# A change to a kernel

A Trainium2 kernel in raw Bass. Each change is traced through the code before it is run; then its result is given, and at the end why.

## The inputs

From the reference program:

~~~python
kernel_name = 'mk_adaln_attn_ffn_d1_seqx_r8_5a3939'
~~~

The reference program's inputs, by name, type and shape:

~~~text
x: float32 [32, 32, 512]
itok_B_0_30: int32 [32]
itok_B_0_7: int32 [32]
L0_cond_weights: float32 [32, 32, 32]
L0_attn_wq: float32 [512, 512]
L0_attn_wk: float32 [512, 512]
L0_attn_wv: float32 [512, 512]
L0_attn_wo: float32 [512, 512]
L0_cond2_W: float32 [512, 512]
L0_cond2_Wr: float32 [8, 512]
L0_cond2_A: float32 [8, 16, 512]
L0_cond2_B: float32 [8, 512, 16]
L0_ffn_up: float32 [16, 32, 128]
L0_ffn_down: float32 [16, 128, 32]
L0_ffn_perm: int32 [512]
~~~

## The kernel

This version passes the check below. Parts that the changes do not touch are left out, as marked.

~~~python
from contextlib import ExitStack
import numpy as np
import concourse.bass as bass
from concourse import mybir
F32 = mybir.dt.float32
F32R = mybir.dt.float32r
I32 = mybir.dt.int32
U32 = mybir.dt.uint32
ALU = mybir.AluOpType
ACT = mybir.ActivationFunctionType
AX_X = mybir.AxisListType.X
P = 128
B, T, D = 32, 32, 512
NH, HD = 32, 16
E, R = 8, 16
FH, FD, FM = 16, 32, 128
LANG_BIAS, SCALING = 5.0, 2.0
KC = D // P
TILES = B * T // P
BT = P // T
GT = 2
G = TILES // GT
N = GT * P
HC = P // HD
XS = 3
MASKED = -1.0e30
NEVER = -3.0e38
_AT = {}
_W = 0
# ... lines 30 to 33 left out
CW = _W
# ... lines 35 to 37 left out
    def put(name, v):
        c[:, _AT[name][0]:_AT[name][1]] = v
# ... lines 40 to 54 left out
def build(nc, x, subj, lang, wcond, wq, wk, wv, wo, w2, wr, wa, wb, up, down, perm, consts, cols, out):
    ctx = ExitStack()
    with ctx:
        def sb(name, shape, dt=F32):
            return ctx.enter_context(nc.sbuf_tensor(name, shape, dt))
        def sem(name):
            return ctx.enter_context(nc.semaphore(name))
        WT = {n: sb(f"{n}T", [P, 2, KC, D], F32R) for n in ("wq", "wk", "wv", "wo", "w2")}
# ... lines 63 to 68 left out
        cst = sb("cst", [P, CW])
# ... lines 70 to 81 left out
        y2 = sb("y2", [P, 2, KC, N], F32R)
# ... lines 83 to 86 left out
        permc = sb("permc", [P, KC], I32)
        raw_q = pbd[:, :, :, :, :].rearrange("p a b c d -> p (a b c d)").rearrange("p (c k) -> p c k", c=KC)
# ... lines 89 to 100 left out
        def attn_out(g):
            return y2 if g + 1 < G else xc
        def pT(i):
            return pr[:, (i - 1) % 5, :, :]
# ... lines 105 to 110 left out
        def cut(*shape):
            n = int(np.prod(shape))
            v = small[:, _s[0]:_s[0] + n]
            _s[0] += n
            return v if len(shape) == 1 else v.rearrange("p (a b) -> p a b", a=shape[0])
# ... lines 116 to 118 left out
        permf = cut(KC)
# ... lines 120 to 124 left out
        def con(name):
            return cst[:, _AT[name][0]:_AT[name][1]]
        ident = con("ident")
        rings = {r: [ctx.enter_context(nc.psum_tensor(f"ps_{r}{i}", [P, 512], F32)) for i in range(2)]
# ... lines 129 to 131 left out
        def A(g, k):
            return "A", 8 * g + k
        def S_scores(g, i):
            return "S", 4 * g + 2 * max(0, g - 1) + i
        def S_down(g, h):
            return "S", 4 * min(g + 2, G) + 2 * g + h
        def C(g, k):
            return "C", NPREP - D_PREP + 10 * g + k
        PREP = {"wq": 0, "wk": 4, "wv": 8, "w2": 12, "wo": 16, "b": 20, "a": 21, "r": 22}
        NPREP = 23
        def prep(name, k=0):
            n = PREP[name] + k
            return "DC"[n // 2 % 2], n // 4 * 2 + n % 2
        D_PREP = sum(n // 2 % 2 == 0 for n in range(NPREP))
        def Dd(g, k):
            return "D", D_PREP + 12 * g + k
        COND, Q, K_, V = 0, 2, 4, 6
        PV, WO, XT, LR, LH, LT, GTR = 0, 2, 4, 6, 7, 8, 9
        W_, UP, UN = 0, 2, 10
        def bank(item):
            r, n = item
            return rings[r][n % 2]
        def wait_free(eng, item):
            r, n = item
            if n >= 2:
                eng.wait_ge(free[r][n % 2], n // 2)
        def wait_full(eng, item):
            r, n = item
            eng.wait_ge(full[r][n % 2], n // 2 + 1)
        def wait_read(eng, item):
            r, n = item
            eng.wait_ge(free[r][n % 2], n // 2 + 1)
        def wait_prep(eng, name, n=4):
            wait_read(eng, prep(name, n - 1))
        def wait_scored(eng, n):
            if n % 2:
                wait_full(eng, S_scores(n // 8, n // 2 % 4))
            else:
                eng.wait_ge(scored, n // 2 + 1)
        def wait_pv(eng, n):
            tile, c = n // 4, n % 4
            if c == 3:
                wait_full(eng, C(tile // GT, PV + tile % GT))
            else:
                eng.wait_ge(pv_done, 3 * tile + c + 1)
        def wait_down(eng, g, c):
            if c % 2:
                wait_full(eng, S_down(g, c // 2))
            else:
                eng.wait_ge(downed, 2 * g + c // 2 + 1)
        def s_full(item):
            return full[item[0]][item[1] % 2]
        def s_free(item):
            return free[item[0]][item[1] % 2]
        d_x = [sem(f"d_x{g}") for g in range(G)]
        d_cst, d_cols, d_ids, d_permc = sem("d_cst"), sem("d_cols"), sem("d_ids"), sem("d_permc")
        d_w = {n: sem(f"d_{n}") for n in ("wq", "wk", "wv", "wo", "w2")}
        d_lora, d_up, d_dn, d_wg = sem("d_lora"), sem("d_up"), sem("d_dn"), [sem(f"d_wg{g}") for g in range(G)]
        d_out = [sem(f"d_out{g}") for g in range(G)]
        idx_ready, permf_ready = sem("idx_ready"), sem("permf_ready")
        setup = sem("setup")
        wbd_ready = sem("wbd_ready")
        vz_zero = sem("vz_zero")
        prep_hi = sem("prep_hi")
        pick_ready, unperm_ready, up_hi, up_ready = sem("pick_ready"), sem("unperm_ready"), sem("up_hi"), sem("up_ready")
        xc_hi = sem("xc_hi")
        rot_shuf, rot_sin, roped = sem("rot_shuf"), sem("rot_sin"), sem("roped")
        kbd_v, kbd_p, scored = sem("kbd_v"), sem("kbd_p"), sem("scored")
        maxed, shifted, exped = sem("maxed"), sem("shifted"), sem("exped")
        summed, recip, normed, turned = sem("summed"), sem("recip"), sem("normed"), sem("turned")
        pbd_v, pbd_a, pv_done = sem("pbd_v"), sem("pbd_a"), sem("pv_done")
        o_hi = sem("o_hi")
        x1_hi = sem("x1_hi")
        gstep, gex_ready = sem("gstep"), sem("gex_ready")
        gap, gexp = sem("gap"), sem("gexp")
        hg_hi, hg_ready = sem("hg_hi"), sem("hg_ready")
        x2_hi = sem("x2_hi")
        downed = sem("downed")
        y_hi = sem("y_hi")
        x_d = x.rearrange("(g t b) c d -> g (b c) t d", g=G, t=GT)
        out_d = out.rearrange("(g t b) c d -> g (b c) t d", g=G, t=GT)
        w_d = {"wq": wq, "wk": wk, "wv": wv, "wo": wo}
        block = ctx.enter_context(nc.Block())
        @block.sync
        def _(sp):
            def load_x(g):
                sp.dma_start(xs[:, g % XS, :, :], x_d[g]).then_inc(d_x[g], 16)
            def load_w(name, dst):
                sp.dma_start(dst, w_d[name].rearrange("(c p) k -> p c k", p=P)).then_inc(d_w[name], 16)
            with nc.allow_non_contiguous_dma(reason="512 indices, once"):
                sp.dma_start(permc[:, :], perm.rearrange("(c p) -> p c", p=P)).then_inc(d_permc, 16)
            sp.dma_start(cst[:, :], consts).then_inc(d_cst, 16)
            load_w("wq", raw_q)
            load_x(0)
            sp.wait_ge(d_wg[0], 16 * GT)
            load_w("wk", raw_k)
            load_w("wv", raw_v)
            sp.dma_start(colidx, cols.partition_broadcast(P)).then_inc(d_cols, 16)
            load_w("wo", raw_o)
            wait_prep(sp, "wq")
            sp.dma_start(raw_a, wa.rearrange("e r d -> (e r) d")).then_inc(d_lora, 16)
            for c in range(KC):
                sp.dma_start(raw_b[:, c, :, :], wb[:, P * c:P * c + P, :].rearrange("e p r -> p e r")
                             ).then_inc(d_lora, 16)
            sp.dma_start(raw_r[0:E, :], wr).then_inc(d_lora, 16)
            sp.dma_start(raw_p, perm.partition_broadcast(P)).then_inc(d_lora, 16)
            for j in range(4):
                sp.dma_start(raw_up[FD * j:FD * j + FD, :, :],
                             up.rearrange("(c j) d m -> j d c m", j=4)[j]).then_inc(d_up, 16)
            sp.dma_start(dn[:, :, :], down.rearrange("h m d -> m h d")).then_inc(d_dn, 16)
            wait_prep(sp, "wo")
            load_x(1)
            load_x(2)
            for g in range(G):
                for t in range(GT):
                    wait_read(sp, Dd(g, UN + t))
                    if g == G - 1:
                        sp.dma_start(out_d[g, :, t, :], xs[:, g % XS, t, :]).then_inc(d_out[g], 16)
                if g < G - 1:
                    sp.dma_start(out_d[g], xs[:, g % XS, :, :]).then_inc(d_out[g], 16)
                if g + XS < G:
                    sp.wait_ge(d_out[g], 16)
                    load_x(g + XS)
            for g in range(G):
                sp.wait_ge(d_out[g], 16 * GT if g == G - 1 else 16)
        @block.gpsimd
        def _(pool):
            pool.memset(vz[:, :, :, :], 0.0).then_inc(vz_zero, 1)
            pool.wait_ge(idx_ready, 1)
            for t in range(TILES):
                pool.indirect_dma_start(out=wg[:, t, :], out_offset=None,
                                        in_=wcond.rearrange("s c d -> (s c) d"),
                                        in_offset=bass.IndirectOffsetOnAxis(ap=idx[:, t:t + 1], axis=0)
                                        ).then_inc(d_wg[t // GT], 16)
            pool.wait_ge(d_permc, 16)
            wait_prep(pool, "wk")
            for c in range(KC):
                pool.indirect_dma_start(out=raw_w2[:, c, :], out_offset=None, in_=w2,
                                        in_offset=bass.IndirectOffsetOnAxis(
                                            ap=permc[:, c:c + 1].bitcast(U32), axis=0)
                                        ).then_inc(d_w["w2"], 16)
            def rope(g, i):
                n = 4 * g + i
                dst = (qr, kr)[i // 2][:, 2 * (i % 2):2 * (i % 2) + 2, :].rearrange("p c (b d) -> p (c b) d", d=T)
                rv = rot[:, :, :].rearrange("p c (b d) -> p (c b) d", d=T)
                pool.wait_ge(rot_shuf, n + 1)
                pool.tensor_tensor(rv, rv, con("sin").unsqueeze(1).to_broadcast([P, 2 * N // T, T]),
                                   ALU.mult).then_inc(rot_sin, 1)
                pool.wait_ge(rot_sin, n + 1)
                wait_read(pool, A(g, (Q, K_)[i // 2] + i % 2))
                pool.tensor_tensor(dst, dst, rv, ALU.add).then_inc(roped, 1)
            def k_blocks(g, t, c):
                n = 8 * g + 4 * t + c
                if n == 1:
                    pool.wait_ge(up_ready, 4)
                pool.wait_ge(roped, 4 * g + (4 if c >= 2 else 3))
                if n >= KC:
                    wait_scored(pool, n - KC)
                kv = kr[:, c, P * t:P * t + P].rearrange("p (b s) -> p b s", b=BT)
                pool.tensor_tensor(
                    kbd[:, c, :, :].rearrange("p b (h s) -> p b h s", h=HC),
                    kv.unsqueeze(2).to_broadcast([P, BT, HC, T]),
                    con("head").unsqueeze(1).unsqueeze(3).to_broadcast([P, BT, HC, T]),
                    ALU.mult).then_inc(kbd_p, 1)
            def shift(g, i):
                n = 4 * g + i
                pool.wait_ge(maxed, n + 1)
                pool.tensor_tensor(pr[:, i, :, :], pr[:, i, :, :],
                                   mx[:, i, :].unsqueeze(2).to_broadcast([P, NH // 2, T]),
                                   ALU.subtract).then_inc(shifted, 1)
            def norm(g, i):
                n = 4 * g + i
                pool.wait_ge(recip, n + 1)
                pool.tensor_tensor(pr[:, i, :, :], pr[:, i, :, :],
                                   mx[:, i, :].unsqueeze(2).to_broadcast([P, NH // 2, T]),
                                   ALU.mult).then_inc(normed, 1)
            for i in range(4):
                rope(0, i)
            k_blocks(0, 0, 1)
            k_blocks(0, 0, 3)
            for g in range(G):
                k_blocks(g, 1, 1)
                shift(g, 0)
                shift(g, 1)
                k_blocks(g, 1, 3)
                shift(g, 2)
                shift(g, 3)
                norm(g, 0)
                norm(g, 1)
                norm(g, 2)
                if g == 0:
                    rope(1, 0)
                norm(g, 3)
                if g + 1 < G:
                    for i in range(1 if g == 0 else 0, 4):
                        rope(g + 1, i)
                    k_blocks(g + 1, 0, 1)
                    k_blocks(g + 1, 0, 3)
        @block.tensor
        def _(pe):
            def mm3(dst, hi_l, lo_l, hi_r, lo_r, start, stop, skip=False):
                pe.matmul(dst, hi_l, hi_r, start=start, stop=False, skip_group_check=skip)
                pe.matmul(dst, hi_l, lo_r, start=False, stop=False, skip_group_check=skip)
                return pe.matmul(dst, lo_l, hi_r, start=False, stop=stop, skip_group_check=skip)
            def prep_w(name, raw):
                pe.wait_ge(d_w[name], 64 if name == "w2" else 16)
                if name == "wq":
                    pe.wait_ge(d_cst, 16)
                for k in range(KC):
                    it = prep(name, k)
                    wait_free(pe, it)
                    for c in range(KC):
                        last = pe.transpose(bank(it)[:, P * c:P * c + P], raw[:, c, P * k:P * k + P], ident)
                    last.then_inc(s_full(it), 1)
            def cond(g, t):
                pe.wait_ge(d_x[g], 16)
                pe.wait_ge(wbd_ready, g + 1)
                it = A(g, COND + t)
                wait_free(pe, it)
                for c in range(KC):
                    last = pe.matmul(bank(it)[:, P * c:P * c + P], xs[:, g % XS, t, P * c:P * c + P],
                                     wbd[:, t, :, :], start=True, stop=True)
                last.then_inc(s_full(it), 1)
            def qk(g, name, first, i):
                W = WT[name]
# ... lines 357 to 368 left out
            def v(g, t):
                it = A(g, V + t)
                wait_free(pe, it)
                W = WT["wv"]
                for k in range(KC):
                    last = mm3(bank(it)[:, :], xc[:, 0, k, P * t:P * t + P], xc[:, 1, k, P * t:P * t + P],
                               W[:, 0, k, :], W[:, 1, k, :], k == 0, k == KC - 1)
                last.then_inc(s_full(it), 1)
            def scores(g, i):
# ... lines 378 to 381 left out
                for c in (2 * half, 2 * half + 1):
                    n = 8 * g + 4 * t + c
                    pe.wait_ge((kbd_v, kbd_p)[c % 2], n // 2 + 1)
                    for b in range(BT):
                        at = P * t + T * b
                        last = pe.matmul(bank(it)[T * b:T * b + T, N * (c % 2):N * (c % 2) + N],
                                         qr[:, c, at:at + T], kbd[:, c, b, :], start=True, stop=True)
                    last.then_inc(scored if c % 2 == 0 else s_full(it), 1)
            def pv(g, t, c):
                it = C(g, PV + t)
                if c == 0:
                    wait_free(pe, it)
                    wait_read(pe, A(g, V + t))
                n = 8 * g + 4 * t + c
                pe.wait_ge(pbd_v, n + 1)
                pe.wait_ge(pbd_a, n + 1)
                for e in range(2):
                    for j in range(4):
                        last = pe.matmul(bank(it)[32 * j:32 * j + 32, P * c:P * c + P],
                                         vz[:, t, 4 * c + j, HD * e:HD * e + 2 * HD],
                                         pbd[:, c % 2, 2 * j + e, :, :],
                                         start=(e == 0), stop=(e == 1), skip_group_check=True)
                last.then_inc(pv_done if c < KC - 1 else s_full(it), 1)
            def wo_proj(g, t):
                it = C(g, WO + t)
                wait_free(pe, it)
                wait_read(pe, C(g, PV + t))
                W, o = WT["wo"], attn_out(g)
                for k in range(KC):
                    last = mm3(bank(it)[:, :], o[:, 0, k, P * t:P * t + P], o[:, 1, k, P * t:P * t + P],
                               W[:, 0, k, :], W[:, 1, k, :], k == 0, k == KC - 1)
                last.then_inc(s_full(it), 1)
            def turn_x1(g, t):
                it = C(g, XT + t)
                wait_free(pe, it)
                wait_read(pe, C(g, WO + t))
                for c in range(KC):
                    last = pe.transpose(bank(it)[:, P * c:P * c + P], xs[:, g % XS, t, P * c:P * c + P], ident)
                last.then_inc(s_full(it), 1)
# ... lines 421 to 435 left out
            def turn_logits(g):
                it = C(g, LT)
                wait_free(pe, it)
                wait_read(pe, C(g, LR))
                for t in range(GT):
                    last = pe.transpose(bank(it)[:, E * t:E * t + E], lg[:, P * t:P * t + P], ident[0:E, 0:E])
                last.then_inc(s_full(it), 1)
            def turn_gates(g):
                it = C(g, GTR)
                wait_free(pe, it)
                pe.wait_ge(gex_ready, g + 1)
                for t in range(GT):
                    last = pe.transpose(bank(it)[:, P * t:P * t + P],
                                        gex[:, t, :, :].rearrange("p e r -> p (e r)"), ident)
                last.then_inc(s_full(it), 1)
            def experts_base(g, c):
                it = Dd(g, W_ + c // 2)
                if c % 2 == 0:
                    wait_free(pe, it)
                W, h = WT["w2"], c % 2
                for k in range(KC):
                    mm3(bank(it)[:, N * h:N * h + N], W[:, 0, k, P * c:P * c + P], W[:, 1, k, P * c:P * c + P],
                        x1[:, 0, k, :], x1[:, 1, k, :], h == 0 and k == 0, False, skip=True)
            def experts_lora(g, i):
                it = Dd(g, W_ + i)
                pe.wait_ge(hg_ready, g + 1)
                for h in range(2):
                    c = 2 * i + h
                    last = mm3(bank(it)[:, N * h:N * h + N], bT[:, 0, P * c:P * c + P], bT[:, 1, P * c:P * c + P],
                               hg[:, 0, :], hg[:, 1, :], False, h == 1, skip=True)
                last.then_inc(s_full(it), 1)
            def ffn_up(g, i):
                it = Dd(g, UP + i)
                wait_free(pe, it)
                wait_read(pe, Dd(g, W_ + i // 4))
                c = i // 2
                for h in range(2):
                    j = 2 * (i % 2) + h
                    last = mm3(bank(it)[:, N * h:N * h + N], upP[:, 0, c, j, :], upP[:, 1, c, j, :],
                               y2[:, 0, c, :], y2[:, 1, c, :], True, True)
                last.then_inc(s_full(it), 1)
            def ffn_down(g, c):
                it = S_down(g, c // 2)
                if c % 2 == 0:
                    wait_free(pe, it)
                for i in range(2):
                    wait_read(pe, Dd(g, UP + 2 * c + i))
                for j in range(4):
                    last = pe.matmul(bank(it)[32 * j:32 * j + 32, N * (c % 2):N * (c % 2) + N],
                                     dn[:, 4 * c + j, :], act[:, (2 * c + j // 2) % 4, j % 2, :],
                                     start=True, stop=True)
                last.then_inc(downed if c % 2 == 0 else s_full(it), 1)
            def unpermute(g, t):
                it = Dd(g, UN + t)
                wait_free(pe, it)
                for i in range(2):
                    wait_read(pe, S_down(g, i))
                for c in range(KC):
                    for part in range(2):
                        last = pe.matmul(bank(it)[:, :], y2[:, part, c, P * t:P * t + P], unperm[:, c, :],
                                         start=(c == 0 and part == 0), stop=(c == KC - 1 and part == 1))
                last.then_inc(s_full(it), 1)
            def ffn_first(g):
                for i in range(4):
                    ffn_up(g, i)
                ffn_down(g, 0)
                ffn_up(g, 4)
                ffn_up(g, 5)
                ffn_down(g, 1)
            def ffn_last(g):
                ffn_up(g, 6)
                ffn_up(g, 7)
                ffn_down(g, 2)
                ffn_down(g, 3)
            def prep_b():
                it = prep("b")
                wait_free(pe, it)
                pe.wait_ge(d_lora, 16 * (3 + KC))
                pe.wait_ge(pick_ready, KC)
                for c in range(KC):
                    last = pe.matmul(bank(it)[:, :], raw_b[:, c, :, :].rearrange("p e r -> p (e r)"),
                                     pick[:, c, :], start=(c == 0), stop=(c == KC - 1))
                last.then_inc(s_full(it), 1)
            def prep_ar():
                for name, raw, n in (("a", raw_a, P), ("r", raw_r[0:E, :], E)):
                    it = prep(name)
                    wait_free(pe, it)
                    for k in range(KC):
                        last = pe.transpose(bank(it)[:, n * k:n * k + n], raw[:, P * k:P * k + P],
                                            ident[0:n, 0:n])
                    last.then_inc(s_full(it), 1)
# ... lines 527 to 529 left out
            prep_w("wk", raw_k)
            wait_prep(pe, "wq")
            qk(0, "wq", Q, 0)
            prep_w("wv", raw_v)
# ... lines 534 to 549 left out
            for g in range(G):
# ... lines 551 to 588 left out
                elif g + 1 < G:
# ... lines 590 to 593 left out
                    unpermute(g - 1, 1)
                    pv(g, 0, 2)
                    qk(g + 1, "wq", Q, 1)
                    pv(g, 0, 3)
                    qk(g + 1, "wk", K_, 0)
                    pv(g, 1, 0)
                    qk(g + 1, "wk", K_, 1)
                    pv(g, 1, 1)
                    v(g + 1, 0)
                    pv(g, 1, 2)
                    pv(g, 1, 3)
                    wo_proj(g, 0)
                    v(g + 1, 1)
                else:
                    pv(g, 0, 0)
                    pv(g, 0, 1)
                    ffn_up(g - 1, 6)
                    ffn_up(g - 1, 7)
                    pv(g, 0, 2)
                    ffn_down(g - 1, 2)
                    ffn_down(g - 1, 3)
                    pv(g, 0, 3)
                    pv(g, 1, 0)
                    pv(g, 1, 1)
                    wo_proj(g, 0)
                    pv(g, 1, 2)
                    pv(g, 1, 3)
                turn_x1(g, 0)
                if g == G - 1:
                    unpermute(g - 1, 0)
                wo_proj(g, 1)
                if g == 0:
                    wait_prep(pe, "r", 1)
                    pe.wait_ge(up_ready, 4)
                    pe.wait_ge(unperm_ready, KC)
                    pe.wait_ge(d_dn, 16)
            turn_x1(G - 1, 1)
            unpermute(G - 2, 1)
            lora_down(G - 1)
            turn_logits(G - 1)
# ... lines 634 to 644 left out
        def _(sc):
            def copy(dst, src):
                return sc.activation(dst, src, ACT.Copy)
            def prep_his(name, n, dst):
                for k in range(n):
                    it = prep(name, k)
                    wait_full(sc, it)
                    copy(dst(k), bank(it)[:, 0:dst(k).free_size()]).then_inc(prep_hi, 1)
            def cond_hi(g, t):
                it = A(g, COND + t)
                wait_full(sc, it)
                copy(xc[:, 0, :, P * t:P * t + P], bank(it)[:, :].rearrange("p (c n) -> p c n", c=KC)
                     ).then_inc(xc_hi, 1)
            def v_out(g, t):
                it = A(g, V + t)
                if g == 0 and t == 0:
                    sc.wait_ge(vz_zero, 1)
                wait_full(sc, it)
                dst = vz[:, t, :, :].rearrange("p q (s f) -> p q s f", f=HD)[:, :, 0:3:2, :]
                copy(dst, bank(it)[:, :].rearrange("p (q s f) -> p q s f", s=2, f=HD)).then_inc(s_free(it), 1)
            def exp(g, i):
                sc.wait_ge(shifted, 4 * g + i + 1)
                sc.activation(pr[:, i, :, :], pr[:, i, :, :], ACT.Exp, scale=float(HD) ** -0.5
                              ).then_inc(exped, 1)
            def gate_exp(g):
                sc.wait_ge(gap, g + 1)
                sc.activation(e2, e2, ACT.Exp).then_inc(gexp, 1)
            def gelu_table(g):
                sc.activation(unused[:, g:g + 1], con("pos"), ACT.Gelu)
            def h_out(g):
                it = C(g, LH)
                wait_full(sc, it)
                copy(hs, bank(it)[:, 0:N]).then_inc(s_free(it), 1)
            def probs_block(g, t, c):
                n = 8 * g + 4 * t + c
                sc.wait_ge(turned, 4 * g + 2 * t + c // 2 + 1)
                if n >= 2:
                    wait_pv(sc, n - 2)
                if n == 0:
                    wait_prep(sc, "r", 1)
                src = pT(2 * t + c // 2)[:, HC * (c % 2):HC * (c % 2) + HC, :]
                b = BT - 1
                sc.activation(pbd[:, c % 2, :, b, :], src, ACT.Copy, scale=con("seq")[:, b:b + 1]
                              ).then_inc(pbd_a, 1)
            def split_hi(it, dst, s):
                wait_full(sc, it)
                copy(dst, bank(it)[:, :].rearrange("p (c n) -> p c n", n=dst.shape[-1])).then_inc(s, 1)
            def gelu(g, i):
                it = Dd(g, UP + i)
                n = 8 * g + i
                wait_full(sc, it)
                if n >= 4:
                    wait_down(sc, (n - 4) // 8, (n - 4) % 8 // 2)
                sc.activation(act[:, i % 4, :, :], bank(it)[:, :].rearrange("p (h n) -> p h n", h=2), ACT.Gelu
                              ).then_inc(s_free(it), 1)
            def x2_his(g):
                for i in range(2):
                    split_hi(Dd(g, W_ + i), y2[:, 0, 2 * i:2 * i + 2, :], x2_hi)
            def ffn(g):
                last = g == G - 2
                for i in range(4):
                    gelu(g, i)
                if last:
                    exp(g + 1, 2)
                    exp(g + 1, 3)
                    probs_block(g + 1, 0, 0)
                    probs_block(g + 1, 0, 1)
                gelu(g, 4)
                gelu(g, 5)
                if not last:
                    split_hi(S_down(g, 0), y2[:, 0, 0:2, :], y_hi)
                gelu(g, 6)
                gelu(g, 7)
                if last:
                    probs_block(g + 1, 0, 2)
                    split_hi(S_down(g, 0), y2[:, 0, 0:2, :], y_hi)
                    probs_block(g + 1, 0, 3)
                elif g + 1 < G:
                    probs_block(g + 1, 0, 0)
                    probs_block(g + 1, 0, 1)
                split_hi(S_down(g, 1), y2[:, 0, 2:4, :], y_hi)
            sc.dma_start(ids[:, 0, :], subj.partition_broadcast(P)).then_inc(d_ids, 16)
            sc.dma_start(ids[:, 1, :], lang.partition_broadcast(P)).then_inc(d_ids, 16)
            prep_his("wq", KC, lambda k: WT["wq"][:, 0, k, :])
            cond_hi(0, 0)
            cond_hi(0, 1)
            prep_his("wk", KC, lambda k: WT["wk"][:, 0, k, :])
            prep_his("wv", KC, lambda k: WT["wv"][:, 0, k, :])
            sc.wait_ge(d_up, 64)
            for j in range(4):
# ... lines 735 to 745 left out
            for g in range(G):
# ... lines 747 to 756 left out
                    ffn(g - 1)
                if g + 1 < G:
                    exp(g, 2)
                    exp(g, 3)
                    if g == 0:
                        probs_block(g, 0, 0)
                        probs_block(g, 0, 1)
                    probs_block(g, 0, 2)
                    probs_block(g, 0, 3)
                probs_block(g, 1, 0)
                split_hi(C(g, PV), attn_out(g)[:, 0, :, 0:P], o_hi)
                probs_block(g, 1, 1)
                probs_block(g, 1, 2)
                probs_block(g, 1, 3)
                if g + 1 < G:
                    v_out(g + 1, 0)
                split_hi(C(g, PV + 1), attn_out(g)[:, 0, :, P:2 * P], o_hi)
                if g + 1 < G:
                    v_out(g + 1, 1)
                split_hi(C(g, XT), x1[:, 0, :, 0:P], x1_hi)
                if g + 2 < G:
                    cond_hi(g + 2, 0)
                split_hi(C(g, XT + 1), x1[:, 0, :, P:2 * P], x1_hi)
            h_out(G - 1)
            gate_exp(G - 1)
# ... lines 782 to 785 left out
        def _(ve):
            steps = [0]
            def step(ins):
                steps[0] += 1
                ins.then_inc(setup, 1)
                ve.wait_ge(setup, steps[0])
            def split_lo(it, hi, lo, s_hi, n_hi):
                ve.wait_ge(s_hi, n_hi)
                src = bank(it)[:, 0:hi.free_size()]
                if len(hi.shape) == 3:
                    src = src.rearrange("p (c n) -> p c n", n=hi.shape[-1])
                wait_full(ve, it)
                ve.tensor_tensor(lo, src, hi.bitcast(F32), ALU.subtract).then_inc(s_free(it), 1)
            def prep_los(name, n, w):
                for k in range(n):
                    it = prep(name, k)
                    split_lo(it, w(k, 0), w(k, 1), prep_hi, PREP[name] + k + 1)
            def cond_lo(g, t):
                at = slice(P * t, P * t + P)
                split_lo(A(g, COND + t), xc[:, 0, :, at], xc[:, 1, :, at], xc_hi, GT * g + t + 1)
            def blocks(g):
                ve.wait_ge(d_wg[g], 16 * GT)
                if g:
                    wait_full(ve, A(g - 1, COND + 1))
                for b in range(BT):
                    i = ve.tensor_scalar(wbd[:, :, b, :], wg[:, GT * g:GT * g + GT, :],
                                         con("seq")[:, b:b + 1], None, ALU.mult)
                i.then_inc(wbd_ready, 1)
            def rope(g, i):
                n = 4 * g + i
                it = A(g, (Q, K_)[i // 2] + i % 2)
                dst = (qr, kr)[i // 2][:, 2 * (i % 2):2 * (i % 2) + 2, :].rearrange("p c (b d) -> p (c b) d", d=T)
                src = bank(it)[:, :]
                wait_full(ve, it)
                if n:
                    ve.wait_ge(roped, n)
                half = HD // 2
                order = [(j + half) if j % HD < half else (j - half) for j in range(32)]
                ve.stream_shuffle(rot[:, :, :].rearrange("p c n -> p (c n)"), src, order).then_inc(rot_shuf, 1)
                ve.tensor_tensor(dst, src.rearrange("p (c d) -> p c d", d=T),
                                 con("cos").unsqueeze(1).to_broadcast([P, 2 * N // T, T]), ALU.mult
                                 ).then_inc(s_free(it), 1)
            def k_blocks(g, t, c):
                n = 8 * g + 4 * t + c
                ve.wait_ge(roped, 4 * g + (4 if c >= 2 else 3))
                if n >= KC:
                    wait_scored(ve, n - KC)
                if n == 0:
                    ve.wait_ge(up_ready, 4)
                kv = kr[:, c, P * t:P * t + P].rearrange("p (b s) -> p b s", b=BT)
                ve.tensor_tensor(
                    kbd[:, c, :, :].rearrange("p b (h s) -> p b h s", h=HC),
                    kv.unsqueeze(2).to_broadcast([P, BT, HC, T]),
                    con("head").unsqueeze(1).unsqueeze(3).to_broadcast([P, BT, HC, T]),
                    ALU.mult).then_inc(kbd_v, 1)
            def mask(g, i):
                it = S_scores(g, i)
                n = 4 * g + i
                wait_full(ve, it)
                if n == 0:
                    wait_prep(ve, "b", 1)
                ve.tensor_tensor(pr[:, i, :, :], bank(it)[:, :].rearrange("p (h s) -> p h s", s=T),
                                 con("causal").unsqueeze(1).to_broadcast([P, NH // 2, T]), ALU.add
                                 ).then_inc(s_free(it), 1)
            def row_max(g, i):
                wait_read(ve, S_scores(g, i))
                ve.tensor_reduce(mx[:, i, :], pr[:, i, :, :], AX_X, ALU.max).then_inc(maxed, 1)
            def mask_max(g, i):
                mask(g, i)
                row_max(g, i)
            def sums(g, i):
                n = 4 * g + i
                ve.wait_ge(exped, n + 1)
                ve.tensor_reduce(sm[:, i, :], pr[:, i, :, :], AX_X, ALU.add).then_inc(summed, 1)
                ve.wait_ge(summed, n + 1)
                ve.reciprocal(mx[:, i, :], sm[:, i, :]).then_inc(recip, 1)
            def turn(g, i):
                ve.wait_ge(normed, 4 * g + i + 1)
                if g == 0 and i == 0:
                    ve.wait_ge(unperm_ready, KC)
                if i:
                    ve.wait_ge(turned, 4 * g + i)
                ve.transpose(pT(i), pr[:, i, :, :]).then_inc(turned, 1)
            def probs_blocks(g, t, c):
                n = 8 * g + 4 * t + c
                ve.wait_ge(turned, 4 * g + 2 * t + c // 2 + 1)
                if n >= 2:
                    wait_pv(ve, n - 2)
                if n == 0:
                    wait_prep(ve, "r", 1)
                src = pT(2 * t + c // 2)[:, HC * (c % 2):HC * (c % 2) + HC, :]
                for b in range(BT - 1):
                    i = ve.tensor_scalar(pbd[:, c % 2, :, b, :], src, con("seq")[:, b:b + 1], None, ALU.mult)
                i.then_inc(pbd_v, 1)
            def o_lo(g, t):
                at = slice(P * t, P * t + P)
                o = attn_out(g)
                split_lo(C(g, PV + t), o[:, 0, :, at], o[:, 1, :, at], o_hi, GT * g + t + 1)
            def add_x(g, t):
                it = C(g, WO + t)
                wait_full(ve, it)
                ve.tensor_tensor(xs[:, g % XS, t, :], bank(it)[:, :], xs[:, g % XS, t, :], ALU.add
                                 ).then_inc(s_free(it), 1)
            def x1_lo(g, t):
                at = slice(P * t, P * t + P)
                split_lo(C(g, XT + t), x1[:, 0, :, at], x1[:, 1, :, at], x1_hi, GT * g + t + 1)
            def logits_out(g):
                it = C(g, LR)
                wait_full(ve, it)
                ve.tensor_copy(lg, bank(it)[0:E, 0:N]).then_inc(s_free(it), 1)
            gsteps = [0]
            def gate(ins):
                gsteps[0] += 1
                ins.then_inc(gstep, 1)
                ve.wait_ge(gstep, gsteps[0])
# ... lines 901 to 903 left out
                def w(v):
                    return v.unsqueeze(2).to_broadcast(wide)
# ... lines 906 to 930 left out
            def gate_h(g):
                it = C(g, GTR)
                wait_full(ve, it)
                wait_read(ve, C(g, LH))
                ve.tensor_tensor(hgf, bank(it)[:, 0:N], hs, ALU.mult).then_inc(s_free(it), 1)
                wait_read(ve, it)
                ve.tensor_copy(hg[:, 0, :], hgf).then_inc(hg_hi, 1)
                ve.wait_ge(hg_hi, g + 1)
                ve.tensor_tensor(hg[:, 1, :], hgf, hg[:, 0, :].bitcast(F32), ALU.subtract).then_inc(hg_ready, 1)
            def x2_lo(g, i):
                at = slice(2 * i, 2 * i + 2)
                split_lo(Dd(g, W_ + i), y2[:, 0, at, :], y2[:, 1, at, :], x2_hi, 2 * g + i + 1)
            def y_lo(g, i):
                at = slice(2 * i, 2 * i + 2)
                split_lo(S_down(g, i), y2[:, 0, at, :], y2[:, 1, at, :], y_hi, 2 * g + i + 1)
            def add_ffn(g, t):
                it = Dd(g, UN + t)
                wait_full(ve, it)
                ve.tensor_tensor(xs[:, g % XS, t, :], bank(it)[:, :], xs[:, g % XS, t, :], ALU.add
                                 ).then_inc(s_free(it), 1)
            ve.wait_ge(d_ids, 32)
            ve.wait_ge(d_cst, 16)
            for b in range(BT):
                at = slice(T * b, T * b + T)
                i = ve.tensor_scalar(idx[at, :], ids[at, 0, b:B:BT], float(T), con("pos")[at, :],
                                     ALU.mult, ALU.add)
            i.then_inc(idx_ready, 1)
            for b in range(BT):
                at = slice(T * b, T * b + T)
                i = ve.tensor_copy(langf[at, :], ids[at, 1, b:B:BT])
            step(i)
            ve.wait_ge(d_permc, 16)
            ve.tensor_copy(permf, permc[:, :]).then_inc(permf_ready, 1)
            step(ve.tensor_tensor(bias, con("expert").unsqueeze(1).to_broadcast([P, TILES, E]),
                                  langf.unsqueeze(2).to_broadcast([P, TILES, E]), ALU.is_equal))
            step(ve.tensor_scalar(bias, bias, LANG_BIAS, None, ALU.mult))
            prep_los("wq", KC, lambda k, s: WT["wq"][:, s, k, :])
            blocks(0)
            cond_lo(0, 0)
            cond_lo(0, 1)
            prep_los("wk", KC, lambda k, s: WT["wk"][:, s, k, :])
            blocks(1)
            rope(0, 0)
            prep_los("wv", KC, lambda k, s: WT["wv"][:, s, k, :])
            wait_prep(ve, "wv")
            ve.wait_ge(d_lora, 16 * (3 + KC))
            for c in range(KC):
                ve.tensor_scalar(pick[:, c, :], raw_p, con("row")[:, c:c + 1], None, ALU.is_equal
                                 ).then_inc(pick_ready, 1)
            rope(0, 1)
            for j in range(4):
                ve.wait_ge(up_hi, j + 1)
                ve.scalar_tensor_tensor(out=upP[:, 1, :, j, :], in0=raw_up, scalar=con("seq")[:, j:j + 1],
                                        in1=upP[:, 0, :, j, :].bitcast(F32), op0=ALU.mult, op1=ALU.subtract
                                        ).then_inc(up_ready, 1)
            rope(0, 2)
            prep_los("w2", KC, lambda k, s: WT["w2"][:, s, k, :])
            rope(0, 3)
# ... lines 989 to 991 left out
            prep_los("b", 1, lambda k, s: bT[:, s, :])
            ve.wait_ge(permf_ready, 1)
            ve.wait_ge(d_cols, 16)
            for c in range(KC):
                ve.tensor_scalar(unperm[:, c, :], colidx, permf[:, c:c + 1], None, ALU.is_equal
                                 ).then_inc(unperm_ready, 1)
            for g in range(G):
# ... lines 999 to 1014 left out
                if g:
                    x2_lo(g - 1, 0)
                    x2_lo(g - 1, 1)
                    if g + 1 < G:
                        cond_lo(g + 1, 1)
                mask_max(g, 3)
                if g and g + 2 < G:
                    blocks(g + 2)
                sums(g, 0)
                sums(g, 1)
                if g == 0:
                    sums(g, 2)
                turn(g, 0)
                if g == 0:
                    rope(1, 0)
                    sums(g, 3)
                    turn(g, 1)
                    probs_blocks(g, 0, 0)
                    probs_blocks(g, 0, 1)
                    rope(1, 1)
                    turn(g, 2)
                    turn(g, 3)
                    probs_blocks(g, 0, 2)
                    rope(1, 2)
                    probs_blocks(g, 0, 3)
                    probs_blocks(g, 1, 0)
                    rope(1, 3)
                    o_lo(g, 0)
                    probs_blocks(g, 1, 1)
                    blocks(2)
                    probs_blocks(g, 1, 2)
                    probs_blocks(g, 1, 3)
                elif g + 1 < G:
                    turn(g, 1)
                    probs_blocks(g, 0, 0)
                    y_lo(g - 1, 0)
                    probs_blocks(g, 0, 1)
                    y_lo(g - 1, 1)
                    sums(g, 2)
                    sums(g, 3)
                    rope(g + 1, 0)
                    turn(g, 2)
                    turn(g, 3)
                    probs_blocks(g, 0, 2)
                    add_ffn(g - 1, 0)
                    probs_blocks(g, 0, 3)
                    add_ffn(g - 1, 1)
                    rope(g + 1, 1)
                    probs_blocks(g, 1, 0)
                    rope(g + 1, 2)
                    o_lo(g, 0)
                    probs_blocks(g, 1, 1)
                    probs_blocks(g, 1, 2)
                    rope(g + 1, 3)
                    probs_blocks(g, 1, 3)
                else:
                    turn(g, 1)
                    probs_blocks(g, 0, 0)
                    probs_blocks(g, 0, 1)
                    sums(g, 2)
                    sums(g, 3)
                    turn(g, 2)
                    turn(g, 3)
                    probs_blocks(g, 0, 2)
                    probs_blocks(g, 0, 3)
                    y_lo(g - 1, 0)
                    probs_blocks(g, 1, 0)
                    y_lo(g - 1, 1)
                    probs_blocks(g, 1, 1)
                    o_lo(g, 0)
                    probs_blocks(g, 1, 2)
                    probs_blocks(g, 1, 3)
                add_x(g, 0)
                o_lo(g, 1)
                if g + 1 < G:
                    k_blocks(g + 1, 0, 0)
                    k_blocks(g + 1, 0, 2)
                x1_lo(g, 0)
                if g == G - 1:
                    add_ffn(g - 1, 0)
                add_x(g, 1)
                if g + 1 < G and g + 2 < G:
                    cond_lo(g + 2, 0)
                x1_lo(g, 1)
            add_ffn(G - 2, 1)
            logits_out(G - 1)
            gates(G - 1)
            gate_h(G - 1)
            x2_lo(G - 1, 0)
            x2_lo(G - 1, 1)
            y_lo(G - 1, 0)
            y_lo(G - 1, 1)
            add_ffn(G - 1, 0)
            add_ffn(G - 1, 1)
_INS = ["x", "itok_B_0_30", "itok_B_0_7", "L0_cond_weights", "L0_attn_wq", "L0_attn_wk", "L0_attn_wv",
        "L0_attn_wo", "L0_cond2_W", "L0_cond2_Wr", "L0_cond2_A", "L0_cond2_B", "L0_ffn_up", "L0_ffn_down",
        "L0_ffn_perm"]
def kernel(**inputs):
# ... lines 1113 to 1117 left out
    def give(name, a):
        a = np.ascontiguousarray(a)
        arrays[name] = a
        args.append(nc.dram_tensor(name, a.shape, mybir.dt.from_np(a.dtype), kind="ExternalInput").ap())
# ... lines 1122 to 1125 left out
    args.append(nc.dram_tensor("out_0", (B, T, D), F32, kind="ExternalOutput").ap())
# ... lines 1127 to 1130 left out
~~~

## The check

Each version is built for the chip and then run in the instruction-level simulator with its race detector on. The run must end, and the outputs must be finite and agree with the reference within bounds. A version can fail by a data race, a semaphore race, a deadlock, NaN or inf, wrong values, a read of memory that it has not written, or a refusal by the build. The simulator fills memory that was never written with NaN and refuses most reads of bytes that still belong to an earlier tile. The race detector takes semaphore waits and drains, with what follows from them, as order. Queue order serves between TensorE's matmuls and transposes, except in the row-tile case below; on another engine it does not order a compute instruction's write after an earlier compute instruction's read, whatever the distance. It also counts as data races, when nothing orders them, two engines on one PSUM bank and 32-partition quadrant, reads included; two matmuls from different row tiles of one tiling mode into one bank and quadrant; and two Pool instructions in which different Q7 cores both read or both write the same 16 partitions, the cores being counted from each operand's start partition. A wait on an engine's compute instruction covers its earlier compute instructions. Most reads of SBUF or PSUM bytes last written under another tensor's name are refused, padding included.

## Change 1, to the kernel above

~~~diff
--- before.py
+++ after.py
@@ -218,11 +218,13 @@
                 sp.dma_start(xs[:, g % XS, :, :], x_d[g]).then_inc(d_x[g], 16)
             def load_w(name, dst):
                 sp.dma_start(dst, w_d[name].rearrange("(c p) k -> p c k", p=P)).then_inc(d_w[name], 16)
+            sp.dma_start(cst[:, :], consts).then_inc(d_cst, 16)
+            wq_rows = wq.rearrange("(c p) k -> p c k", p=P)
+            for h in (slice(0, D // 2), slice(D // 2, D)):
+                sp.dma_start(raw_q[:, :, h], wq_rows[:, :, h]).then_inc(d_w["wq"], 16)
+            load_x(0)
             with nc.allow_non_contiguous_dma(reason="512 indices, once"):
                 sp.dma_start(permc[:, :], perm.rearrange("(c p) -> p c", p=P)).then_inc(d_permc, 16)
-            sp.dma_start(cst[:, :], consts).then_inc(d_cst, 16)
-            load_w("wq", raw_q)
-            load_x(0)
             sp.wait_ge(d_wg[0], 16 * GT)
             load_w("wk", raw_k)
             load_w("wv", raw_v)
@@ -317,13 +319,17 @@
                 shift(g, 2)
                 shift(g, 3)
                 norm(g, 0)
-                norm(g, 1)
-                norm(g, 2)
                 if g == 0:
                     rope(1, 0)
+                norm(g, 1)
+                if g == 0:
+                    rope(1, 1)
+                elif g + 1 < G:
+                    rope(g + 1, 0)
+                norm(g, 2)
                 norm(g, 3)
                 if g + 1 < G:
-                    for i in range(1 if g == 0 else 0, 4):
+                    for i in range(2 if g == 0 else 1, 4):
                         rope(g + 1, i)
                     k_blocks(g + 1, 0, 1)
                     k_blocks(g + 1, 0, 3)
@@ -338,6 +344,8 @@
                 if name == "wq":
                     pe.wait_ge(d_cst, 16)
                 for k in range(KC):
+                    if name == "wq" and k == KC // 2:
+                        pe.wait_ge(d_w[name], 32)
                     it = prep(name, k)
                     wait_free(pe, it)
                     for c in range(KC):
@@ -605,22 +613,19 @@
                     wo_proj(g, 0)
                     v(g + 1, 1)
                 else:
+                    ffn_up(g - 1, 6)
                     pv(g, 0, 0)
+                    ffn_up(g - 1, 7)
                     pv(g, 0, 1)
-                    ffn_up(g - 1, 6)
-                    ffn_up(g - 1, 7)
-                    pv(g, 0, 2)
                     ffn_down(g - 1, 2)
                     ffn_down(g - 1, 3)
+                    pv(g, 0, 2)
                     pv(g, 0, 3)
-                    pv(g, 1, 0)
-                    pv(g, 1, 1)
+                    unpermute(g - 1, 0)
                     wo_proj(g, 0)
-                    pv(g, 1, 2)
-                    pv(g, 1, 3)
+                    for c in range(KC):
+                        pv(g, 1, c)
                 turn_x1(g, 0)
-                if g == G - 1:
-                    unpermute(g - 1, 0)
                 wo_proj(g, 1)
                 if g == 0:
                     wait_prep(pe, "r", 1)
@@ -702,27 +707,27 @@
                     split_hi(Dd(g, W_ + i), y2[:, 0, 2 * i:2 * i + 2, :], x2_hi)
             def ffn(g):
                 last = g == G - 2
-                for i in range(4):
+                for i in range(6):
                     gelu(g, i)
                 if last:
+                    probs_block(g + 1, 0, 0)
+                    gelu(g, 6)
+                    probs_block(g + 1, 0, 1)
+                    gelu(g, 7)
+                    split_hi(S_down(g, 0), y2[:, 0, 0:2, :], y_hi)
                     exp(g + 1, 2)
                     exp(g + 1, 3)
-                    probs_block(g + 1, 0, 0)
-                    probs_block(g + 1, 0, 1)
-                gelu(g, 4)
-                gelu(g, 5)
-                if not last:
+                    probs_block(g + 1, 0, 2)
+                    split_hi(S_down(g, 1), y2[:, 0, 2:4, :], y_hi)
+                    probs_block(g + 1, 0, 3)
+                else:
                     split_hi(S_down(g, 0), y2[:, 0, 0:2, :], y_hi)
-                gelu(g, 6)
-                gelu(g, 7)
-                if last:
-                    probs_block(g + 1, 0, 2)
-                    split_hi(S_down(g, 0), y2[:, 0, 0:2, :], y_hi)
-                    probs_block(g + 1, 0, 3)
-                elif g + 1 < G:
-                    probs_block(g + 1, 0, 0)
-                    probs_block(g + 1, 0, 1)
-                split_hi(S_down(g, 1), y2[:, 0, 2:4, :], y_hi)
+                    gelu(g, 6)
+                    gelu(g, 7)
+                    if g + 1 < G:
+                        probs_block(g + 1, 0, 0)
+                        probs_block(g + 1, 0, 1)
+                    split_hi(S_down(g, 1), y2[:, 0, 2:4, :], y_hi)
             sc.dma_start(ids[:, 0, :], subj.partition_broadcast(P)).then_inc(d_ids, 16)
             sc.dma_start(ids[:, 1, :], lang.partition_broadcast(P)).then_inc(d_ids, 16)
             prep_his("wq", KC, lambda k: WT["wq"][:, 0, k, :])
@@ -763,8 +768,11 @@
                         probs_block(g, 0, 1)
                     probs_block(g, 0, 2)
                     probs_block(g, 0, 3)
-                probs_block(g, 1, 0)
+                if g < G - 1:
+                    probs_block(g, 1, 0)
                 split_hi(C(g, PV), attn_out(g)[:, 0, :, 0:P], o_hi)
+                if g == G - 1:
+                    probs_block(g, 1, 0)
                 probs_block(g, 1, 1)
                 probs_block(g, 1, 2)
                 probs_block(g, 1, 3)
@@ -959,17 +967,17 @@
                 at = slice(T * b, T * b + T)
                 i = ve.tensor_copy(langf[at, :], ids[at, 1, b:B:BT])
             step(i)
-            ve.wait_ge(d_permc, 16)
-            ve.tensor_copy(permf, permc[:, :]).then_inc(permf_ready, 1)
             step(ve.tensor_tensor(bias, con("expert").unsqueeze(1).to_broadcast([P, TILES, E]),
                                   langf.unsqueeze(2).to_broadcast([P, TILES, E]), ALU.is_equal))
             step(ve.tensor_scalar(bias, bias, LANG_BIAS, None, ALU.mult))
+            blocks(0)
             prep_los("wq", KC, lambda k, s: WT["wq"][:, s, k, :])
-            blocks(0)
             cond_lo(0, 0)
             cond_lo(0, 1)
             prep_los("wk", KC, lambda k, s: WT["wk"][:, s, k, :])
             blocks(1)
+            ve.wait_ge(d_permc, 16)
+            ve.tensor_copy(permf, permc[:, :]).then_inc(permf_ready, 1)
             rope(0, 0)
             prep_los("wv", KC, lambda k, s: WT["wv"][:, s, k, :])
             wait_prep(ve, "wv")
@@ -1021,22 +1029,21 @@
                 if g and g + 2 < G:
                     blocks(g + 2)
                 sums(g, 0)
-                sums(g, 1)
-                if g == 0:
-                    sums(g, 2)
-                turn(g, 0)
                 if g == 0:
                     rope(1, 0)
-                    sums(g, 3)
-                    turn(g, 1)
+                    sums(g, 1)
+                    turn(g, 0)
                     probs_blocks(g, 0, 0)
                     probs_blocks(g, 0, 1)
                     rope(1, 1)
-                    turn(g, 2)
-                    turn(g, 3)
+                    turn(g, 1)
+                    sums(g, 2)
+                    sums(g, 3)
                     probs_blocks(g, 0, 2)
                     rope(1, 2)
                     probs_blocks(g, 0, 3)
+                    turn(g, 2)
+                    turn(g, 3)
                     probs_blocks(g, 1, 0)
                     rope(1, 3)
                     o_lo(g, 0)
@@ -1045,19 +1052,21 @@
                     probs_blocks(g, 1, 2)
                     probs_blocks(g, 1, 3)
                 elif g + 1 < G:
+                    sums(g, 1)
+                    turn(g, 0)
                     turn(g, 1)
                     probs_blocks(g, 0, 0)
                     y_lo(g - 1, 0)
                     probs_blocks(g, 0, 1)
                     y_lo(g - 1, 1)
+                    rope(g + 1, 0)
+                    probs_blocks(g, 0, 2)
                     sums(g, 2)
                     sums(g, 3)
-                    rope(g + 1, 0)
+                    probs_blocks(g, 0, 3)
+                    add_ffn(g - 1, 0)
                     turn(g, 2)
                     turn(g, 3)
-                    probs_blocks(g, 0, 2)
-                    add_ffn(g - 1, 0)
-                    probs_blocks(g, 0, 3)
                     add_ffn(g - 1, 1)
                     rope(g + 1, 1)
                     probs_blocks(g, 1, 0)
@@ -1068,20 +1077,23 @@
                     rope(g + 1, 3)
                     probs_blocks(g, 1, 3)
                 else:
+                    sums(g, 1)
+                    turn(g, 0)
+                    probs_blocks(g, 0, 0)
                     turn(g, 1)
-                    probs_blocks(g, 0, 0)
                     probs_blocks(g, 0, 1)
+                    probs_blocks(g, 0, 2)
+                    y_lo(g - 1, 0)
+                    probs_blocks(g, 0, 3)
                     sums(g, 2)
                     sums(g, 3)
+                    y_lo(g - 1, 1)
                     turn(g, 2)
                     turn(g, 3)
-                    probs_blocks(g, 0, 2)
-                    probs_blocks(g, 0, 3)
-                    y_lo(g - 1, 0)
                     probs_blocks(g, 1, 0)
-                    y_lo(g - 1, 1)
+                    o_lo(g, 0)
                     probs_blocks(g, 1, 1)
-                    o_lo(g, 0)
+                    add_ffn(g - 1, 0)
                     probs_blocks(g, 1, 2)
                     probs_blocks(g, 1, 3)
                 add_x(g, 0)
@@ -1090,8 +1102,6 @@
                     k_blocks(g + 1, 0, 0)
                     k_blocks(g + 1, 0, 2)
                 x1_lo(g, 0)
-                if g == G - 1:
-                    add_ffn(g - 1, 0)
                 add_x(g, 1)
                 if g + 1 < G and g + 2 < G:
                     cond_lo(g + 2, 0)
~~~

### Trace

1. Hunks in order.
   - sync: `cst` goes first; wq is loaded by two DMAs into column halves of `raw_q`, both incrementing `d_w["wq"]`; x(0) follows, then `permc`.
   - gpsimd: `rope(1,1)` and `rope(g+1,0)` move between norms.
   - tensor `prep_w`: for wq, a wait for 32 is added at k == 2.
   - tensor, last group: ffn_up 6/7, down 2/3, `unpermute(g-1,0)`, `wo_proj(g,0)` and the pv calls are reordered (rings C, D, S).
   - scalar `ffn`: gelu 4/5 come earlier, exp 2/3 later. Last group: `split_hi(C(g,PV))` precedes `probs_block(g,1,0)`.
   - vector: the `permf` copy moves later and `blocks(0)` earlier.
   - vector: sums, turns, ropes, y_lo, o_lo and `add_ffn(g-1,0)` are reordered in all three branches.

2. Constants: TILES = 8, G = 4, KC = 4, D = 512. The halves are columns 0:256 and 256:512. In `raw_q` both cover 128 partitions, 4 chunks and 256 floats, so together they fill the tensor. The DMA shapes match and the runs are 1 KiB.

3. Is each wq wait tied to one DMA? `sp.dma_start(raw_q[:, :, h], ...).then_inc(d_w["wq"], 16)` runs twice with no wait on sync between the two. PE runs `pe.wait_ge(d_w[name], 64 if name == "w2" else 16)`, which is 16 for wq. It then transposes `raw[:, c, P * k:P * k + P]`. Trips k = 0 and k = 1 read columns 0:128 and 128:256, the first half. At k = 2, `pe.wait_ge(d_w[name], 32)` covers both halves before columns 256:512 are read.

4. Does queue order make value 16 mean the first half? The Trainium skill's DMA page says completion is not FIFO per issuing engine. It also says that two in-flight DMAs sharing one semaphore can fill a partial count with each other's increments. Value 16 can therefore be the second DMA's increment, or a mix of engine increments from both. The `d_cst` wait names another semaphore and says nothing about wq. No wait on sync separates the two issues. The wait for 16 can thus be met by different increments, and the reads at k = 0 and 1 then have no order after the first half's write.

5. Do the older counts share this pattern? `d_lora` is waited at its total 16 * (3 + KC) = 112, from one A, four B, one R and one perm DMA. w2 is waited at 64 of 64, `d_ids` at 32 of 32, `d_wg` at 32 of 32 per group, and `d_up` at 64 of 64. The last `d_out` is waited at 32 of 32. Each is a full total, so only the new wq wait of 16 is partial.

6. `permc` and `permf`: pool still waits `d_permc` before its w2 gathers. Vector waits 16 before the copy, and `unperm` waits `permf_ready`. These stay closed. `blocks(0)` waits `d_wg[0]` at 32 and `d_cst` earlier. `idx_ready` precedes it on vector, so the pool gathers can proceed, and no cycle forms with sync's `d_wg[0]` wait.

7. g = 0, vector against pool. Vector runs sums 0, rope(1,0), sums 1, turn 0, probs 0 and 1, rope(1,1), turn 1, sums 2 and 3. Pool runs norm 0, rope(1,0), norm 1, rope(1,1), norm 2, norm 3, rope(1,2). Norm 1 needs recip 2, which comes after vector's rope(1,0). Vector's rope(1,1) waits `roped` >= 5, which pool's rope(1,0) supplies. Vector's rope(1,2) waits 6, supplied before norm 2. Norm 2 and norm 3 need sums issued before vector's rope(1,2). The chain advances. Overwriting `qr` follows mask 3, which has waited for the last scores.

8. `pr` slots: pT(0) is slot 4, pT(1) slot 0, pT(2) slot 1, pT(3) slot 2. Turn 1 waits `turned` 1 before overwriting slot 0, and turn 2 waits 2 before overwriting slot 1. `probs_blocks(0,2)` needs `turned` 2, and turn 1 precedes it in every branch.

9. Middle groups, g = 1 and 2: vector's rope(g+1,0) comes before sums 2, and pool has rope(g+1,0) before norm 2, so the two agree. Part of the PE order around the first qk is left out; the printed lines show no new cycle.

10. Last group, g = 3. PE does up 6, pv 0, up 7, pv 1, down 2, down 3. Scalar does probs 0, gelu 6, probs 1, gelu 7, split S_down 0, exp 2, exp 3, probs 2, split S_down 1, probs 3. Each pv finds its probs block, and down 2 and 3 find gelu 4 to 7. Vector's probs 2 needs pv 0, probs 3 needs pv 1, and sums 2 and 3 need the exps. Then y_lo 1 frees S_down 1. That feeds `unpermute(2,0)`, whose UN item comes after the UP items of ring D.

11. Still g = 3: `wo_proj(3,0)` waits for the read of C(3,0), which is o_lo(3,0), after vector's probs (1,0). That block needs only pv (0,2). Scalar's PV split needs pv (0,3), already issued ahead of the unpermute. pv (1,0) follows and releases probs (1,2). `add_ffn(2,0)` needs only that unpermute. No cycle appears, and the output store still waits for `Dd(g, UN + t)` to be read.

12. Weighing: the reorderings close on the printed waits. The fault is at the start of the program: PE's wait for 16 on `d_w["wq"]` with two unordered 16-increments in flight. The ambiguity is structural on every schedule, whereas actual stale data depends on timing. The forecast is a semaphore race, reported ahead of the data race on `raw_q` that it permits.

Verdict before the run: it fails with a semaphore race (chance of passing: 6 in 100).

### Result

The version failed with a semaphore race.

~~~text
SemaphoreRace: PE (I-333) waits for semaphore $124 d_wq >= 16, which can be met by SP (I-53) (incremented it to 16) and also by SP (I-54) (incremented it to 32): on hardware the wait may pass after either.
~~~

## Trying a fix

Step 4 found this fault. PE I-333 is the wait for 16 on `d_wq`; SP I-53 and I-54 are the two half loads, each adding 16. Each half needs its own semaphore, which keeps the early start. Step 5 rules out other printed partial counts.

~~~diff
--- before.py
+++ after.py
@@ -186,5 +186,5 @@
         d_x = [sem(f"d_x{g}") for g in range(G)]
         d_cst, d_cols, d_ids, d_permc = sem("d_cst"), sem("d_cols"), sem("d_ids"), sem("d_permc")
-        d_w = {n: sem(f"d_{n}") for n in ("wq", "wk", "wv", "wo", "w2")}
+        d_w = {n: sem(f"d_{n}") for n in ("wq", "wq2", "wk", "wv", "wo", "w2")}
         d_lora, d_up, d_dn, d_wg = sem("d_lora"), sem("d_up"), sem("d_dn"), [sem(f"d_wg{g}") for g in range(G)]
         d_out = [sem(f"d_out{g}") for g in range(G)]
@@ -221,6 +221,6 @@
             sp.dma_start(cst[:, :], consts).then_inc(d_cst, 16)
             wq_rows = wq.rearrange("(c p) k -> p c k", p=P)
-            for h in (slice(0, D // 2), slice(D // 2, D)):
-                sp.dma_start(raw_q[:, :, h], wq_rows[:, :, h]).then_inc(d_w["wq"], 16)
+            for n, h in (("wq", slice(0, D // 2)), ("wq2", slice(D // 2, D))):
+                sp.dma_start(raw_q[:, :, h], wq_rows[:, :, h]).then_inc(d_w[n], 16)
             load_x(0)
             with nc.allow_non_contiguous_dma(reason="512 indices, once"):
@@ -346,5 +346,5 @@
                 for k in range(KC):
                     if name == "wq" and k == KC // 2:
-                        pe.wait_ge(d_w[name], 32)
+                        pe.wait_ge(d_w["wq2"], 16)
                     it = prep(name, k)
                     wait_free(pe, it)
~~~

Each semaphore now has one increment of 16 and a wait for all of it, so trips 0 and 1 follow the write of columns 0:256, and trips 2 and 3 follow both halves. One semaphore more should fit. The remaining risk is a second fault in the reordered groups, which the early message could have hidden; the printed waits close there, but some PE and scalar lines are left out. Chance of passing: 85 in 100.

The patched version passed the check.

The patched version passes, so no second fault showed behind the first under this check; it was not run on a chip. The patch cures the race: each half has its own full count, and both loads can still be in flight together. It gives up only one more semaphore. "Each half needs its own semaphore" is too strong: waiting for 32 before trip 0 also closes the race, but loses the early start. By the rule below, a wait on sync for 16 between the two loads would close it too and keep the early wait, but the loads would then not be in flight together; neither variant was run.

## Why change 1 failed

For a wait for at least a count, an increment it did not count, but which can fill the count in place of one it counted, is safe only if ordered after the wait or after the increments it counted; the second half's is ordered after neither. The Trainium skill's DMA page reports stale reads of this kind on trn2, so the result on a chip could be wrong. Before the change, a single `load_w("wq", raw_q)` made 16 the full total.

The trace in hindsight. The forecast was right. Steps 3 and 4 decided it. The totals of step 5 recount correctly: 16 * (3 + 4) = 112, 64 for w2 and `d_up`, 32 for `d_ids` and each `d_wg`. Step 1's "in all three branches" is too wide: the first branch has no `y_lo` or `add_ffn`, and the last has no rope. Step 9 leaned in part on left-out PE lines around the first `qk`. Step 11's "needs only pv (0,2)" names only the pv wait: `probs_blocks(3,1,0)` also waits for turn 2, which vector issues before it. The patched version keeps every reordering of steps 6 to 11, and the check found no fault in them there; that settles nothing about the chip.

To carry over. Where a wait asks for only part of a semaphore's increments, as when a DMA load is split so that a consumer can start early, check that every increment it does not count is ordered after the wait or after the increments it counts. A semaphore for each piece, waited for at its full count, leaves no such increment.
